# A change to a kernel

A Trainium2 kernel in raw Bass. Each change is traced through the code before it is run; then its result is given, and at the end why.

## The inputs

From the reference program:

~~~python
kernel_name = 'mk_conv_seq_d2_conv_nchw64_d1e6c0'
~~~

The reference program's inputs, by name, type and shape:

~~~text
x: float32 [16, 64, 128, 128]
L0_conv_lpf: float32 [7]
L1_conv_fg_w1: float32 [16, 64]
L1_conv_fg_w2: float32 [64, 16]
L1_conv_q_w: float32 [64, 64]
L1_conv_q_b: float32 [64]
L1_conv_sr1_w: float32 [64, 64, 8, 8]
L1_conv_sr1_b: float32 [64]
L1_conv_ln1_g: float32 [64]
L1_conv_ln1_b: float32 [64]
L1_conv_kv1_w: float32 [64, 128]
L1_conv_kv1_b: float32 [128]
L1_conv_sr2_w: float32 [64, 64, 16, 16]
L1_conv_sr2_b: float32 [64]
L1_conv_ln2_g: float32 [64]
L1_conv_ln2_b: float32 [64]
L1_conv_kv2_w: float32 [64, 128]
L1_conv_kv2_b: float32 [128]
L1_conv_dw_w: float32 [64, 1, 3, 3]
L1_conv_proj_w: float32 [64, 64]
L1_conv_proj_b: float32 [64]
~~~

## The kernel

This version passes the check below. Parts that the changes do not touch are left out, as marked.

~~~python
from contextlib import ExitStack
import numpy as np
import concourse.bass as bass
from concourse import mybir
F32 = mybir.dt.float32
BF16 = mybir.dt.bfloat16
ALU = mybir.AluOpType
ACT = mybir.ActivationFunctionType
AX = mybir.AxisListType
B, C, S = 16, 64, 128
NPIX = S * S
HALF = NPIX // 2
RANK = NPIX // 2
KH = 65
CK = 87
STEPS = 26
WAITS = 4
ORDER = [*range(33, 65), *range(33), *range(65, 128)]
AHEAD = 2
NP = 4
CUTS = [HALF * i // NP for i in range(NP + 1)]
MIDS = [a + int(0.44 * (b - a)) for a, b in zip(CUTS, CUTS[1:])]
SIGNED = sum(b - m for m, b in zip(MIDS, CUTS[1:]))
REMW = np.array([61, 62, 63, 64, 65, 66, 125, 126, 127])
REMY = np.array([128, 129, 130, 131, 132, 256, 257, 258, 259, 260])
BIG = 1.0e30
SMALL = {}
_off = 0
for _n, _w in (("ident", 128), ("pair", 128), ("ones64", 64), ("cdft", 128), ("sdft", 128), ("nsdft", 128),
               ("fdft", 128), ("edft", 128), ("swap", 128), ("phalf", 128),
               ("ut", 261), ("dt", 384), ("d0", 64), ("d1", 64), ("ur", 80), ("w1", 32), ("w2", 128), ("qw", 128), ("qb", 1),
               ("sr1b", 1), ("sr2b", 1), ("ln1g", 1), ("ln1b", 1), ("ln2g", 1), ("ln2b", 1),
               ("kv1w", 128), ("kv2w", 128), ("k1b", 1), ("v1b", 1), ("k2b", 1), ("v2b", 1),
               ("dw", 9), ("pw", 128)):
    SMALL[_n] = (_off, _w)
    _off += _w
NSMALL = _off
class Queue:
    def __init__(self, sem):
        self.sem, self.count, self.ops, self.seen = sem, 0, [], {}
    def wait(self, *tokens):
        for t in tokens:
            if t is not None and self.seen.get(t[0], 0) < t[1]:
                self.seen[t[0]] = t[1]
                self.ops.append(lambda e, t=t: e.wait_ge(t[0], t[1]))
    def do(self, fn, *tokens, inc=True):
        self.wait(*tokens)
        if not inc:
            self.ops.append(fn)
            return None
        self.count += 1
        self.ops.append(lambda e: fn(e).then_inc(self.sem, 1))
        return (self.sem, self.count)
    def dma(self, sem, n, out, in_, *tokens):
        self.wait(*tokens)
        self.ops.append(lambda e: e.dma_start(out, in_).then_inc(sem, 16))
        return (sem, 16 * n)
    def run(self, e):
        for op in self.ops:
            op(e)
def program(nc, xa, xb, lev, msel, xh, small, sr1w, sr2w, restw, out, nb=B):
    ctx = ExitStack()
    with ctx:
        def sb(name, shape, dt=F32):
            return ctx.enter_context(nc.sbuf_tensor(name, shape, dt))
        def sem(name):
            return ctx.enter_context(nc.semaphore(name))
        cst = sb("cst", [128, NSMALL])
        R5 = sb("R5", [128, 2048])
        R6 = sb("R6", [128, 8192])
        R1 = sb("R1", [128, 10240])
        R2 = sb("R2", [128, 8448])
        Z = sb("Z", [128, C, S])
        R4 = sb("R4", [128, 8448])
        W = sb("Wk", [128, 3072])
# ... lines 76 to 80 left out
        KST = sb("KST", [104, 4, 320], BF16)
        identb = sb("identb", [128, 128], BF16)
        ps = ctx.enter_context(nc.psum_tensor("ps", [128, 8, 512], F32))
        def c(name, rows=128):
            o, w = SMALL[name]
            return cst[0:rows, o:o + w]
# ... lines 87 to 91 left out
        XH = [(R4, R2)[k // 4][:, o:o + 1024].rearrange("p (c w) -> p c w", c=8)
              for k, o in enumerate([0, 1024, 2048, 3072, 4352, 5376, 6400, 7424])]
        RE = R1[:, 0:C * KH].rearrange("p (c k) -> p c k", c=C)
        IM = R1[:, C * KH:2 * C * KH].rearrange("p (c k) -> p c k", c=C)
        MAG = R4[:, 0:66 * C].rearrange("p (k c) -> p k c", c=C)
        GATE = R4[:, 66 * C:132 * C].rearrange("p (k c) -> p k c", c=C)
        MAGT = R2[:, 0:33 * 128]
        HID = R2[0:32, 33 * 128:66 * 128]
        XF = R2[:, 0:S * C].rearrange("p (w c) -> p w c", c=C)
        XFT = R4[:, 0:64 * S].rearrange("p (v h) -> p v h", h=S)
        PB = R1[:, :].rearrange("p (b k n) -> p b k n", b=2, k=10)
        T1 = [W[:, 261 * i:261 * i + 261] for i in range(2)]
        Y = [W[:, 522 + 522 * i:1044 + 522 * i].rearrange("p (j n) -> p j n", j=2) for i in range(2)]
        VT = [W[:, 1566 + 261 * i:1827 + 261 * i] for i in range(2)]
        YR = [W[0:80, 2088 + 261 * i:2349 + 261 * i] for i in range(2)]
        T1R = W[0:72, 2610:2871]
        dr = R4[0:80, 7296:8320].rearrange("p (k n) -> p k n", k=8)
        XR = [W[:, 2872 + 72 * i:2944 + 72 * i].rearrange("p (g w) -> p g w", g=8) for i in range(2)]
        V = [R4[0:CK, 4224 + 1536 * i:5760 + 1536 * i].rearrange("p (i g n) -> p i g n", i=3, g=4) for i in range(2)]
        S1 = [W[:, 512 * i:512 * i + 512].rearrange("p (g k) -> p g k", g=4) for i in range(2)]
        SQR = [W[:, 1024 + 260 * i:1284 + 260 * i].rearrange("p (g k) -> p g k", g=4) for i in range(2)]
        SQI = [W[:, 1544 + 260 * i:1804 + 260 * i].rearrange("p (g k) -> p g k", g=4) for i in range(2)]
        A1 = [W[:, 512 * i:512 * i + 512].rearrange("p (g k) -> p g k", g=4) for i in range(2)]
        A2 = [W[:, 1024 + 512 * i:1536 + 512 * i].rearrange("p (g k) -> p g k", g=4) for i in range(2)]
        RR = [W[:, 2048 + 512 * i:2560 + 512 * i] for i in range(2)]
        XS, XQ, XN, KK = (R2[0:64, 320 * i:320 * i + 320] for i in range(4))
        VS = R2[0:64, 1280:1664]
        KS = R2[0:64, 1664:2144].bitcast(BF16).rearrange("p (l k) -> p l k", l=3)
        VX = R2[:, 2944:3328].rearrange("p (b k) -> p b k", b=12)
        XP = R2[:, 2944:3264]
        VP1 = R2[0:64, 2144:2468].rearrange("p (a b) -> p a b", a=18)
        VP2 = R2[0:64, 2468:2568].rearrange("p (a b) -> p a b", a=10)
        QL = R2[:, 3328:4352].bitcast(BF16)
        TAP1 = R1[:, 0:2048].rearrange("p (t o) -> p t o", o=64)
        TAP2 = R1[:, 2048:10240].rearrange("p (t o) -> p t o", o=64)
        QH = R5[:, 0:1024].bitcast(BF16)
        QM = R5[:, 1024:2048].bitcast(BF16)
        QS = [R6[0:104, 4096 * i:4096 * i + 4096].bitcast(BF16)
              .rearrange("p (h n) -> p h n", h=4) for i in range(2)]
        QS.append(R2[0:104, 4352:8448].bitcast(BF16).rearrange("p (h n) -> p h n", h=4))
        MX = [R2[:, 2576 + 16 * i:2592 + 16 * i].rearrange("p (a b) -> p a b", a=4) for i in range(2)]
        M8 = [R2[:, 2608 + 16 * i:2624 + 16 * i].bitcast(BF16).rearrange("p (a b c) -> p a b c", a=4, c=2)
              for i in range(2)]
        RD = [R2[:, 2640 + 16 * i:2656 + 16 * i].rearrange("p (a b) -> p a b", a=4) for i in range(2)]
        RX = [R2[:, 512 * i:512 * i + 512] for i in range(2)]
        MR = [W[0:8, 2560 + 256 * i:2816 + 256 * i].bitcast(BF16) for i in range(2)]
        OR = [W[:, 512 * i:512 * i + 512] for i in range(2)]
        ON = W[:, 1024:1536]
        RS = [W[:, 1536 + 512 * i:2048 + 512 * i] for i in range(2)]
# ... lines 141 to 147 left out
        sems = [sem("s_pe"), sem("s_act"), sem("s_dve"), sem("s_pool")]
        def queues():
            return [Queue(x) for x in sems] + [Queue(None)]
        def load_next(sp, it, half, *after):
            src = (xa, xb)[half][bass.ds(it, 1), :, :, :].rearrange("a c t n -> (a t) c n")
            for t in range(2):
                tok = sp.dma(s_xc[half], t + 1, xc[64 * t:64 * t + 64, 4096 * half:4096 * half + 4096], src[t, :, :], *after)
            return tok
        def load_image(sp, it, k, *after):
            xr = xh[bass.ds(it, 1), :, :].rearrange("a h n -> (a h) n")
            return sp.dma(s_xh[k], 1, XH[k].rearrange("p c w -> p (c w)"), xr[:, 1024 * k:1024 * k + 1024], *after)
        def add_median(pool, k, *after):
            return pool.do(lambda e: e.tensor_tensor(
                XH[k], XH[k], sB[:, 8 * k:8 * k + 8].unsqueeze(2).to_broadcast([128, 8, 128]), ALU.add), *after)
        def load_rest(sp, *after):
            return sp.dma(s_dr, 1, R4[0:80, 7296:8320], restw, *after)
        def median(pe, act, dve, pool, t_xc, bank, bk, after):
# ... lines 165 to 185 left out
            for k in range(STEPS):
                mid = mids[:, k % 2:k % 2 + 1]
                b = dve.do(lambda e, k=k, mid=mid: e.tensor_tensor(mid, lo, hs[:, k + 1:k + 2], ALU.add), a, a2, up)
                for i in range(NP):
                    o0, o1, o2 = CUTS[i], MIDS[i], CUTS[i + 1]
                    a = dve.do(lambda e, i=i, o0=o0, o1=o1, mid=mid: e.tensor_scalar(
                        junk[:, 0:o1 - o0], xc[:, o0:o1], mid, None, ALU.is_le, ALU.add, accum_out=cnt[:, i:i + 1]),
                        b, *t_xc, after, free, a)
                    s_ = act.do(lambda e, i=i, o1=o1, o2=o2, mid=mid: e.activation(
                        junka[:, 0:o2 - o1], xc[:, o1:o2], ACT.Sign, bias=mid, scale=-1.0,
                        accum_out=cnt[:, NP + i:NP + i + 1]), b, *t_xc, after, free, s_)
                    if i == 0 and up is not None:
                        up = dve.do(lambda e: e.tensor_tensor(hi, hi, lift, ALU.min), up)
                    yield
                pe.do(lambda e: e.matmul(P0(NP), lhsT=c("pair"), rhs=cnt[:, 0:NP], start=True, stop=False),
                      a, s_, bk[0], inc=False)
                free = p = pe.do(lambda e: e.matmul(P0(NP), lhsT=c("phalf"), rhs=cnt[:, NP:2 * NP], start=False, stop=True))
                a = bk[0] = dve.do(lambda e: e.tensor_reduce(g, P0(NP), axis=AX.X, op=ALU.add), p)
# ... lines 204 to 225 left out
            a = dve.do(lambda e: e.tensor_reduce(pm[:, 0:1], mm, axis=AX.X, op=ALU.min), a)
            sw = pe.do(lambda e: e.transpose(ps[0:1, bank, 384:512], pm[:, 0:1], c("ident")), a, bk[0])
            a = bk[0] = dve.do(lambda e: e.tensor_copy(row[:, :], ps[0:1, bank, 384:512]), sw)
            a = dve.do(lambda e: e.tensor_tensor(row[:, 0:64], row[:, 0:64], row[:, 64:128], ALU.min), a)
# ... lines 230 to 237 left out
            a = dve.do(lambda e: e.tensor_scalar(q, q, -1.0, 0.0, ALU.mult, ALU.max), a)
            a = dve.do(lambda e: e.tensor_scalar(dg, c("ident", 64)[:, 0:64], q, None, ALU.mult), a)
            yield
            p = pe.do(lambda e: e.matmul(ps[:, bank, 448:512], lhsT=ones[:, :], rhs=dg, start=True, stop=True), a, bk[0])
            bk[0] = dve.do(lambda e: e.tensor_copy(sB[:, :], ps[:, bank, 448:512]), p)
            done.append(bk[0])
        done = []
        def loop(it):
# ... lines 246 to 248 left out
            BA, BC, BT = [0], [3, 4], [5]
            fA, fC, fT, fB, fD = [None] * len(BA), [None] * len(BC), [None] * len(BT), None, None
            bk7 = [None]
            tX, tA, tB, tC, tV, tZ, tR = {}, {}, {}, {}, {}, {}, {}
            freeT, freeY, freeV, freeVT, freeYR = [None] * 2, [None] * 2, [None] * 2, [None] * 2, [None] * 2
            done.clear()
            med = median(pe, act, dve, pool, t_xc, 7, bk7, None)
            def slot(n=1):
                for _ in range(n if open_[0] else 0):
                    next(med, None)
            def rest_in(r):
                k = r % 2
                for w0, w1, o in ((61, 67, 0), (125, 128, 6)):
                    tX[r] = pool.do(lambda e, w0=w0, w1=w1, o=o: e.tensor_copy(
                        XR[k][:, :, o:o + w1 - w0], XH[r][:, :, w0:w1]), tR.get(r - 2))
            def rest_up(r):
                p = pe.do(lambda e: e.matmul(ps[0:72, 7, 0:261], lhsT=XR[r % 2].rearrange("p g w -> p (g w)"), rhs=ut,
                                             start=True, stop=True), tX[r], bk7[0])
                bk7[0] = tR[r] = dve.do(lambda e: e.tensor_copy(T1R, ps[0:72, 7, 0:261]), p, tR.get(r - 1))
            def rest_up2(r):
                p = pe.do(lambda e: e.matmul(ps[0:80, 7, 0:261], lhsT=c("ur", 72), rhs=T1R, start=True, stop=True),
                          tR[r], bk7[0])
                bk7[0] = tR[r] = act.do(lambda e: e.activation(YR[r % 2], ps[0:80, 7, 0:261], ACT.Relu, scale=4.0),
                                        p, freeYR[r % 2])
            open_ = [False]
            for n in range(C + 6):
                open_[0] = n >= WAITS
                if n % 8 == 0 and n < C:
                    rest_in(n // 8)
                if n < C:
# ... lines 279 to 284 left out
                if 0 <= m < C:
                    k, vb, x = m % 2, (m // 4) % 2, m % len(BT)
                    for i in range(3):
                        p = pe.do(lambda e, i=i, k=k, x=x: e.transpose(ps[0:CK, BT[x], 128 * i:128 * i + 128],
                                                                       VT[k][:, CK * i:CK * i + CK], c("ident")),
                                  tC[m], fT[x], inc=i == 2)
                    freeVT[k] = p
                    tV[m] = fT[x] = dve.do(lambda e, m=m, vb=vb, x=x: e.tensor_copy(
                        V[vb][:, :, m % 4, :], ps[0:CK, BT[x], 0:384].rearrange("p (i n) -> p i n", i=3)), p, freeV[vb])
                m = n - 1
                if 0 <= m < C:
# ... lines 296 to 298 left out
                    for j in range(2):
                        p = pe.do(lambda e, j=j, k=k: e.matmul(ps[:, 1 + j, 0:261], lhsT=ut[:, 128 * j:128 * j + 128],
                                                               rhs=T1[k], start=True, stop=True), tA[m], fB, inc=j == 1)
                    freeT[k] = p
                    tB[m] = fB = act.do(lambda e, k=k: e.activation(Y[k], ps[:, 1:3, 0:261], ACT.Relu, scale=4.0),
# ... lines 304 to 307 left out
                m = n - 5
                if 0 <= m < C and m % 4 == 3:
                    gq, vb = m // 4, (m // 4) % 2
                    for i in range(3):
                        p = pe.do(lambda e, i=i, vb=vb: e.matmul(ps[:, 6, :], lhsT=dt[:, i, :], rhs=V[vb][:, i, :, :],
                                                                 start=i == 0, stop=i == 2), tV[m], fD, inc=i == 2)
                    freeV[vb] = p
                    tZ[gq] = fD = dve.do(lambda e, gq=gq: e.tensor_copy(
                        Z[:, 4 * gq:4 * gq + 4, :], ps[:, 6, :].rearrange("p (g w) -> p g w", g=4)), p, (s_out, 16))
                m = n - 2
                if 0 <= m < C:
                    k, r, x = m % 2, m // 8, m % len(BC)
                    for j in range(2):
                        o = slice(64 * j, 64 * j + 64)
                        pe.do(lambda e, k=k, j=j, o=o, x=x: e.matmul(ps[o, BC[x], 0:261], lhsT=c(f"d{j}"), rhs=Y[k][:, j, :],
                                                                start=True, stop=False), tB[m], tR[r], fC[x], inc=False)
                    for j in range(2):
                        o = slice(64 * j, 64 * j + 64)
                        p = pe.do(lambda e, k=k, m=m, r=r, o=o, x=x: e.matmul(ps[o, BC[x], 0:261], lhsT=dr[:, m % 8, o], rhs=YR[r % 2],
                                                                         start=False, stop=True), inc=j == 1)
                    freeY[k] = p
                    if m % 8 == 7:
                        freeYR[r % 2] = p
                    tC[m] = fC[x] = dve.do(lambda e, k=k, x=x: e.tensor_copy(VT[k], ps[:, BC[x], 0:261]), p, freeVT[k])
                slot(1 if n % 3 else 0)
            last_of = {1: fB, 2: fB, 6: fD, **dict(zip(BA, fA)), **dict(zip(BC, fC)), **dict(zip(BT, fT))}
            f1, fr, fi = ([last_of[b], last_of[b + 1]] for b in (0, 2, 4))
            lD = last_of[6]
# ... lines 336 to 338 left out
            for n in range(17):
                slot(1)
                if n < 16:
                    k = n % 2
                    for i in range(4):
                        p = pe.do(lambda e, n=n, i=i, k=k: e.matmul(
                            ps[:, k, 128 * i:128 * i + 128], lhsT=Z[:, 4 * n + i, :], rhs=c("fdft"),
                            start=True, stop=True), tZ[n], f1[k], inc=i == 3)
                    tS[n] = f1[k] = dve.do(lambda e, k=k: e.tensor_copy(
                        S1[k], ps[:, k, :].rearrange("p (g k) -> p g k", g=4)), p, freeS[k], freeT[0], freeT[1], freeY[0], freeY[1], freeVT[0], freeVT[1])
                m = n - 1
                if m >= 0:
# ... lines 351 to 353 left out
                    pe.do(lambda e, k=k, pr=pr: e.matmul(pr, lhsT=c("cdft"), rhs=S1[k][:, :, 0:65],
                                                         start=True, stop=False), tS[m], fr[k], fi[k], inc=False)
                    p1 = pe.do(lambda e, k=k, pr=pr: e.matmul(pr[:, :, 1:64], lhsT=c("sdft"), rhs=S1[k][:, :, 65:128],
                                                              start=False, stop=True))
                    pe.do(lambda e, k=k, pi=pi: e.matmul(pi, lhsT=c("nsdft"), rhs=S1[k][:, :, 0:65],
                                                         start=True, stop=False), inc=False)
                    p2 = pe.do(lambda e, k=k, pi=pi: e.matmul(pi[:, :, 1:64], lhsT=c("cdft"), rhs=S1[k][:, :, 65:128],
                                                              start=False, stop=True))
# ... lines 362 to 375 left out
            for grp in range(9):
                k = grp % 2
                np_ = 4 if grp < 8 else 1
                for i in range(np_):
                    p = pe.do(lambda e, grp=grp, i=i, k=k: e.transpose(
                        ps[:, 5 + k, 128 * i:128 * i + 128],
                        MAG[:, 2 * (4 * grp + i):2 * (4 * grp + i) + 2, :].rearrange("p k c -> p (k c)"),
                        c("ident")), tq, mz, bk[k], inc=i == np_ - 1)
                bk[k] = dve.do(lambda e, grp=grp, np_=np_, k=k: e.tensor_copy(
                    MAGT[:, 512 * grp:512 * grp + 128 * np_], ps[:, 5 + k, 0:128 * np_]), p, freeT[0], freeT[1], tX[7])
                tT.append(bk[k])
            lT = bk
            bk = [f1[0], f1[1]]
            tH = []
            for grp in range(9):
# ... lines 391 to 394 left out
                bk[k] = act.do(lambda e, grp=grp, k=k, w=w: e.activation(HID[:, 512 * grp:512 * grp + w],
                                                                         ps[0:32, k, 0:w], ACT.Gelu), p)
                tH.append(bk[k])
                slot(1)
            lH = bk
            bk = [fr[0], fr[1]]
            tG = None
            for grp in range(9):
                k, np_ = grp % 2, 4 if grp < 8 else 1
                for i in range(np_):
                    pp = 4 * grp + i
                    p = pe.do(lambda e, pp=pp, i=i, k=k: e.matmul(
                        ps[:, 2 + k, 128 * i:128 * i + 128], lhsT=HID[:, 128 * pp:128 * pp + 128], rhs=c("w2", 32),
                        start=True, stop=True), tH[grp], bk[k], inc=i == np_ - 1)
                tG = bk[k] = act.do(lambda e, grp=grp, np_=np_, k=k: e.activation(
                    GATE[:, 8 * grp:8 * grp + 2 * np_, :].rearrange("p k c -> p (k c)"),
# ... lines 411 to 418 left out
            for n in range(18):
# ... lines 420 to 425 left out
                    a3 = pool.do(lambda e, k=k, s4=s4: e.tensor_tensor(A1[k][:, :, 65:128], IM[:, s4, 1:64],
                                                                       gt[:, s4, 1:64], ALU.mult), tG, freeA[k], tI[n])
                    a4 = pool.do(lambda e, k=k, s4=s4: e.tensor_tensor(A2[k][:, :, 65:128], RE[:, s4, 1:64],
                                                                       gt[:, s4, 1:64], ALU.mult), tR[n])
                    tP[n] = (a1, a2, a3, a4)
                    if n == 7:
                        t_w1 = sp.dma(s_w1, 1, TAP1[:, :, :], sr1w, *tP[7])
                        t_w2[1] = sp.dma(s_w2[1], 1, TAP2[:, 33:65, :], sr2w[:, 33:65, :])
                m = n - 1
                if 0 <= m < 16:
                    k = m % 2
                    for i in range(4):
                        o = ps[:, k, 128 * i:128 * i + 128]
                        pe.do(lambda e, o=o, i=i, k=k: e.matmul(o, lhsT=A1[k][:, i, :], rhs=c("cdft"),
                                                                start=True, stop=False), *tP[m], bI[k], inc=False)
                        p = pe.do(lambda e, o=o, i=i, k=k: e.matmul(o, lhsT=A2[k][:, i, :], rhs=c("sdft"),
                                                                    start=False, stop=True), inc=i == 3)
                    freeA[k] = p
                    tRR[m] = bI[k] = act.do(lambda e, k=k: e.activation(RR[k], ps[:, k, :], ACT.Copy), p, freeR[k])
                m = n - 2
                if 0 <= m:
                    k = m % 2
                    p = pe.do(lambda e, k=k: e.matmul(ps[:, 2 + k, :], lhsT=c("edft"), rhs=RR[k],
                                                      start=True, stop=True), tRR[m], bJ[k])
                    freeR[k] = p
                    slot(1)
                    tX[m] = bJ[k] = dve.do(lambda e, m=m, k=k: e.tensor_tensor(
                        XF[:, :, 4 * m:4 * m + 4].rearrange("p w g -> p g w"),
                        ps[:, 2 + k, :].rearrange("p (g w) -> p g w", g=4), Z[:, 4 * m:4 * m + 4, :], ALU.add), p)
            lJ, lI = bJ, bI
            t_w2[0] = sp.dma(s_w2[0], 1, TAP2[:, 0:33, :], sr2w[:, 0:33, :], *tP[15])
            t_w2[2] = sp.dma(s_w2[2], 1, TAP2[:, 65:128, :], sr2w[:, 65:128, :])
            for _ in med:
                pass
            bk = [lT[0], lT[0], lT[1], done[0]]
            tF = []
            for grp in range(16):
                k = grp % 4
                for i in range(4):
                    v = 4 * grp + i
                    p = pe.do(lambda e, v=v, i=i, k=k: e.transpose(
                        ps[:, 4 + k, 128 * i:128 * i + 128], XF[:, 2 * v:2 * v + 2, :].rearrange("p w c -> p (w c)"),
                        c("ident")), tX[15], bk[k], inc=i == 3)
                o = XFT[:, 4 * grp:4 * grp + 4, :]
                src = ps[:, 4 + k, :].rearrange("p (v h) -> p v h", h=S)
                if k % 2:
                    bk[k] = act.do(lambda e, o=o, src=src: e.activation(o, src, ACT.Copy), p, a2, a4, tX[15])
                else:
                    bk[k] = dve.do(lambda e, o=o, src=src: e.tensor_copy(o, src), p, a2, a4, tX[15])
            lF = bk[2:4]
            NU = 8
            b6, b7 = lF[0], lF[1]
            tL, tN, tE, tQm, tU, tMD, tR1, tM8 = {}, {}, {}, {}, {}, {}, {}, {}
            freeU, freeP, freeOR, freeRS, freeMX, freeM8, freeON, freeRD = {}, [None] * 2, [None] * 2, [None] * 2, \
                [None] * 2, [None] * 2, None, [None] * 2
            oo, _ = SMALL["qw"]
            def stage(g, j):
                nonlocal b6
                v0, o = 16 * g + 4 * j, 512 * j
                p = pe.do(lambda e: e.matmul(ps[:, 6, :], lhsT=c("qw"), rhs=XFT[:, v0:v0 + 4, :], start=True, stop=True),
                          b6, lF[0], lF[1])
                gone = [tL[u][0] for u in (2 * g - 2, 2 * g - 1) if u >= 0]
                a = act.do(lambda e: e.activation(QH[:, o:o + 512], ps[:, 6, :], ACT.Identity, bias=c("qb")),
                           p, p1, *gone)
                r = RS[j % 2]
                a = b6 = dve.do(lambda e: e.scalar_tensor_tensor(r, ps[:, 6, :], c("qb"), QH[:, o:o + 512],
                                                                 ALU.add, ALU.subtract), a, freeRS[j % 2])
                a = pool.do(lambda e: e.tensor_copy(QM[:, o:o + 512], r), a, *gone)
                freeRS[j % 2] = pool.do(lambda e: e.tensor_tensor(QL[:, o:o + 512], r, QM[:, o:o + 512], ALU.subtract), a)
                tQm[g] = freeRS[j % 2]
            def load_unit(u, a=0, b=24):
                g, par, k = u // 2, u % 2, u % 3
                for n in range(a, b):
                    r, h = n // 4, n % 4
                    r0 = 64 * par + 16 * h
                    t_ = sp.dma(s_qs[k], 24 * (u // 3) + n + 1, QS[k][16 * r:16 * r + 16, h, :],
                                (QH, QH, QH, QM, QM, QL)[r][r0:r0 + 16, :], tQm[g], freeU.get(u - 3))
                tL[u] = (t_,)
            def maxima(u, s4, i):
                t = 4 * u + s4
                k, h0, blk_, bq = t % 2, 2 * (i % 2), i // 2, i % 2
                for r in range(2):
                    q = QS[u % 3][0:96, h0 + r, 512 * s4 + 128 * blk_:512 * s4 + 128 * blk_ + 128]
                    p = pe.do(lambda e, q=q, r=r: e.matmul(ps[:, 2 + 2 * bq + r, 0:320], lhsT=q, rhs=KST[0:96, h0 + r, :],
                                                           start=True, stop=True),
                              tL[u][0], tK, bM[bq], inc=r == 1)
                bM[bq] = dve.do(lambda e: e.tensor_reduce(MX[k][:, blk_, h0:h0 + 2],
                                                          ps[:, 2 + 2 * bq:4 + 2 * bq, 0:320], axis=AX.X, op=ALU.max), p)
            def split_max(u, s4):
                t = 4 * u + s4
                k = t % 2
                a = dve.do(lambda e: e.tensor_copy(M8[k][:, :, :, 0], MX[k]), *bM, freeM8[k])
                tM8[t] = dve.do(lambda e: e.tensor_tensor(M8[k][:, :, :, 1], MX[k], M8[k][:, :, :, 0], ALU.subtract), a)
            def lay_max(u, s4):
                nonlocal b6
                t = 4 * u + s4
                k, a = t % 2, tM8[t]
                pb = ps[:, 6, 0:256].bitcast(BF16)
                for i in range(4):
                    p = pe.do(lambda e, i=i: e.transpose(pb[0:8, 128 * i:128 * i + 128],
                                                         M8[k][:, i, :, :].rearrange("p a b -> p (a b)"), identb[:, :]),
                              a, b6, inc=i == 3)
                freeM8[k] = p
                a = b6 = act.do(lambda e: e.activation(MR[k], pb[0:8, :], ACT.Copy), p, tN.get(t - 2))
                n = 4 * (t // 2)
                for h in range(4):
                    n += 1
                    tN[t] = sp.dma(s_m[k], n, QS[u % 3][96:104, h, 512 * s4:512 * s4 + 512], MR[k], a, freeU.get(u - 3))
            def scores(t, w):
                u, s4, k, g2 = t // 4, t % 4, t % 2, w % 2
                if w < 8:
                    h, c0 = w // 2, 128 * (w % 2)
                    p = pe.do(lambda e: e.matmul(ps[:, g2, :], lhsT=KST[:, h, c0:c0 + 128],
                                                 rhs=QS[u % 3][:, h, 512 * s4:512 * s4 + 512], start=True, stop=True),
                              tN[t], tL[u][0], bS[g2])
                else:
                    for r in range(2):
                        h = 2 * (w - 8) + r
                        p = pe.do(lambda e, h=h, r=r: e.matmul(
                            ps[64 * r:64 * r + 64, g2, :], lhsT=KST[:, h, 256:320],
                            rhs=QS[u % 3][:, h, 512 * s4:512 * s4 + 512], start=True, stop=True), bS[g2], inc=r == 1)
                if w == 9:
                    freeU[u] = p
                tE[t] = bS[g2] = act.do(lambda e: e.activation(PB[:, k, w, :], ps[:, g2, :], ACT.Exp),
                                        p, freeP[k])
            def weigh(t, i):
                nonlocal b7
                k = t % 2
                for h in range(4):
                    src = 2 * h + i if i < 2 else 8 + h // 2
                    p = pe.do(lambda e, h=h, src=src: e.matmul(
                        ps[32 * h:32 * h + 32, 7, :], lhsT=VX[:, 4 * i + h, :], rhs=PB[:, k, src, :],
                        start=i == 0, stop=i == 2), tE[t], b7, tV, inc=i == 2 and h == 3)
                if i == 2:
                    freeP[k] = p
                    tU[t] = b7 = act.do(lambda e: e.activation(OR[k], ps[:, 7, :], ACT.Copy), p, freeOR[k])
            def denominators(t):
                nonlocal b6
                k = t % 2
                for i in range(4):
                    p = pe.do(lambda e, i=i: e.transpose(ps[:, 6, 128 * i:128 * i + 128], OR[k][:, 128 * i:128 * i + 128],
                                                         c("ident")), tU[t], b6, inc=i == 3)
                b6 = dve.do(lambda e: e.reciprocal(
                    RD[k], ps[:, 6, :].rearrange("p (a h d) -> p a h d", a=4, h=4)[:, :, :, 16]), p, tR1.get(t - 2))
                tR1[t] = pool.do(lambda e: e.tensor_copy(
                    RX[k].rearrange("p (a h d) -> p a h d", a=4, h=4), RD[k].unsqueeze(3).to_broadcast([128, 4, 4, 32])),
                    b6, freeRD[k], tK)
            def normalise(t):
                nonlocal b6
                k = t % 2
                for i in range(4):
                    p = pe.do(lambda e, i=i: e.transpose(ps[:, 6, 128 * i:128 * i + 128], RX[k][:, 128 * i:128 * i + 128],
                                                         c("ident")), tR1[t], b6, inc=i == 3)
                freeRD[k] = p
                freeOR[k] = tMD[t] = b6 = dve.do(lambda e: e.tensor_tensor(ON, OR[k], ps[:, 6, :], ALU.mult), p, freeON)
            def project_out(t):
                nonlocal b6, freeON
                u, s4 = t // 4, t % 4
                w0 = 2 * (16 * (u // 2) + 4 * s4) + u % 2
                for i in range(4):
                    p = pe.do(lambda e, i=i: e.matmul(ps[:, 6, 128 * i:128 * i + 128], lhsT=ON[:, 128 * i:128 * i + 128],
                                                      rhs=c("pw"), start=True, stop=True), tMD[t], b6, inc=i == 3)
                freeON = p
                zz = Z[:, :, w0:w0 + 7:2].rearrange("p c w -> p w c")
                b6 = dve.do(lambda e: e.tensor_tensor(
                    zz, ps[:, 6, :].rearrange("p (w c) -> p w c", w=4)[:, :, 0:64], zz, ALU.add), p)
                return b6
            def conv1():
                for n in range(32):
                    i, j, r = n // 4, n % 4, 64 * (n % 2)
                    p = pe.do(lambda e, n=n, i=i, j=j, r=r: e.matmul(
                        ps[r:r + 64, 0, 0:256].rearrange("p (a b) -> p a b", a=16), lhsT=TAP1[:, n, :],
                        rhs=XFT[:, j::4, i::8], start=n < 2, stop=n >= 30), *lF, lI[0], t_w1, inc=n == 31)
                return p
            def conv2(part):
                for x in range(32 * part, 32 * part + 32):
                    n = ORDER[x]
                    i, j, r = n // 8, n % 8, 64 * (x % 2)
                    p = pe.do(lambda e, n=n, i=i, j=j, r=r, x=x: e.matmul(
                        ps[r:r + 64, 1, 0:64].rearrange("p (a b) -> p a b", a=8), lhsT=TAP2[:, n, :],
                        rhs=XFT[:, j::8, i::16], start=x < 2, stop=x >= 126), lI[1],
                        t_w2[0 if n < 33 else 1 if n < 65 else 2], inc=x == 127)
                return p
            stage(0, 0)
# ... lines 610 to 632 left out
                b = dve.do(lambda e, s0=s0, s1=s1, n=n: e.tensor_scalar(
                    XN[:, s0:s1], XN[:, s0:s1], c(f"ln{n}g", 64), c(f"ln{n}b", 64), ALU.mult, ALU.add), a)
            tap = {}
            for i, (s0, s1, n, vp, w) in enumerate(segs):
                o, _ = SMALL[f"kv{n}w"]
                p = pe.do(lambda e, s0=s0, s1=s1, o=o, i=i: e.matmul(ps[0:64, 4 * i, s0:s1], lhsT=cst[0:64, o:o + 64],
                                                                rhs=XN[:, s0:s1], start=True, stop=True), b)
                a = dve.do(lambda e, s0=s0, s1=s1, n=n, i=i: e.tensor_scalar(
                    KK[:, s0:s1], ps[0:64, 4 * i, s0:s1], c(f"k{n}b", 64), 0.25, ALU.add, ALU.mult), p)
            for i, (s0, s1, n, vp, w) in enumerate(segs):
                o, _ = SMALL[f"kv{n}w"]
                p = pe.do(lambda e, s0=s0, s1=s1, o=o, i=i: e.matmul(ps[0:64, 4 * i + 1, s0:s1], lhsT=cst[0:64, o + 64:o + 128],
                                                                rhs=XN[:, s0:s1], start=True, stop=True), b)
                tap[i] = act.do(lambda e, s0=s0, s1=s1, n=n, vp=vp, w=w, i=i: e.activation(
                    vp[:, 1:w + 1, 1:w + 1], ps[0:64, 4 * i + 1, s0:s1].rearrange("p (a b) -> p a b", a=w),
                    ACT.Identity, bias=c(f"v{n}b", 64)), p, vz)
            a = dve.do(lambda e: e.tensor_copy(KS[:, 0, :], KK), a)
            a1 = dve.do(lambda e: e.tensor_tensor(XQ, KK, KS[:, 0, :], ALU.subtract), a)
            a = dve.do(lambda e: e.tensor_copy(KS[:, 1, :], XQ), a1)
            a = dve.do(lambda e: e.tensor_tensor(KS[:, 2, :], XQ, KS[:, 1, :], ALU.subtract), a)
            fK = [a, a]
            for h in range(4):
                for l in range(3):
                    p = pe.do(lambda e, h=h, l=l: e.matmul(ps[0:96, h % 2, 0:320], lhsT=selk[:, l, h, :],
                                                           rhs=KS[:, l, :], start=l == 0, stop=l == 2),
                              a, tap[1], fK[h % 2], inc=l == 2)
                tK = fK[h % 2] = act.do(lambda e, h=h: e.activation(KST[0:96, h, :], ps[0:96, h % 2, 0:320], ACT.Copy), p)
            for i, (s0, s1, n, vp, w) in enumerate(segs):
                dst = VS[:, 0:256] if n == "1" else VS[:, 256:320]
                dst = dst.rearrange("p (a b) -> p a b", a=w)
                o9, _ = SMALL["dw"]
                av, before = tap[i], [tap[1], tap[1]]
                for t9 in range(9):
                    dx, dy = t9 // 3, t9 % 3
                    sc = cst[0:64, o9 + 3 * dy + dx:o9 + 3 * dy + dx + 1]
                    win = vp[:, dx:dx + w, dy:dy + w]
                    part = (XS, XN)[t9 % 2][:, 0:w * w].rearrange("p (a b) -> p a b", a=w) if t9 else dst
                    m = pool.do(lambda e, part=part, win=win, sc=sc: e.tensor_scalar(part, win, sc, None, ALU.mult),
                                before[t9 % 2], av if t9 == 0 else None)
                    if t9:
                        m = before[t9 % 2] = pool.do(lambda e, dst=dst, part=part: e.tensor_tensor(dst, dst, part, ALU.add),
                                                     m, av)
                    av = m
            av = pool.do(lambda e: e.tensor_copy(VS[:, 320:384], VS[:, 256:320]), av)
            pe.wait(tK, (dve.sem, dve.count))
            bS, bM = [None, None], [None, None]
            for s4 in range(AHEAD):
                for i in range(8):
                    maxima(0, s4, i)
                split_max(0, s4)
                lay_max(0, s4)
            for i in range(3):
                p = pe.do(lambda e, i=i: e.transpose(ps[:, 7, 64 * i:64 * i + 64], VS[:, 128 * i:128 * i + 128],
                                                     c("ident", 64)[:, 0:64]), av, b7, inc=i == 2)
            a0 = [dve.do(lambda e: e.memset(VX[:, 0:8, 16:32], 1.0)), dve.do(lambda e: e.memset(VX[:, 8:12, :], 0.0)),
                  dve.do(lambda e: e.memset(VX[:, 0:8, 0:16], 0.0))]
            for r in range(2):
                a0.append(dve.do(lambda e, r=r: e.memset(VX[64 * r:64 * r + 64, 8 + r:12:2, 16:32], 1.0), *a0))
            for i in range(2):
                dve.do(lambda e, i=i: e.tensor_copy(
                    VX[:, 4 * i:4 * i + 4, 0:16], ps[:, 7, 64 * i:64 * i + 64].rearrange("p (h d) -> p h d", h=4)), p, *a0)
            for r in range(2):
                tV = dve.do(lambda e, r=r: e.tensor_copy(
                    VX[64 * r:64 * r + 64, 8 + r:12:2, 0:16],
                    ps[64 * r:64 * r + 64, 7, 128:192].rearrange("p (h d) -> p h d", h=4)[:, r::2, :]))
            b7 = tV
            load_unit(1)
            last, late, tH = None, None, {}
            NT = 4 * NU
            for t in range(NT + 2):
                u, s4 = t // 4, t % 4
                nu, ns = (t + AHEAD) // 4, (t + AHEAD) % 4
                live, prev, done2 = t < NT, 0 <= t - 1 < NT, t >= 2
                todo = [lambda i=i: maxima(nu, ns, i) for i in range(8)] if nu < NU and live else []
                stages = u // 2 + 1 if live and u % 2 == 0 and s4 in (1, 2) and u // 2 + 1 < 4 else 0
                def some():
                    if todo:
                        todo.pop(0)()
                for w in range(10):
                    if live:
                        scores(t, w)
                    if w == 0 and late:
                        split_max(*late)
                    if w < 8:
                        some()
                    if w == 1 and prev:
                        weigh(t - 1, 0)
                    if w == 1 and late:
                        lay_max(*late)
                    if w == 2 and done2:
                        normalise(t - 2)
                    if w == 3 and prev:
                        weigh(t - 1, 1)
                    if w == 4 and done2:
                        last = project_out(t - 2)
                    if w == 6 and prev:
                        weigh(t - 1, 2)
                    if w in (5, 7) and stages:
                        stage(stages, 2 * s4 - 2 + (w - 5) // 2)
                    if w == 9 and prev:
                        denominators(t - 1)
                    if w == 9 and live and u == 6:
                        for k in (2 * s4, 2 * s4 + 1):
                            tH[k] = load_image(sp, it, k, tQm[3], freeU[5])
                        if s4 == 3:
                            t_dr = load_rest(sp)
                    if w == 9 and live and u == 7:
                        if s4 == 0:
                            t_a = load_next(sp, it, 0, freeU[6])
                        for k in (2 * s4, 2 * s4 + 1):
                            add_median(pool, k, tH[k], done[0])
                    if w == 9 and live:
                        if u % 2 == 0 and s4 == 3 and u + 2 < NU:
                            load_unit(u + 2, 0, 12)
                        if u % 2 and s4 == 0 and u + 1 < NU:
                            load_unit(u + 1, 12, 24)
                        if u % 2 and s4 and u + 2 < NU:
                            load_unit(u + 2, 8 * s4 - 8, 8 * s4)
                late = (nu, ns) if nu < NU and live else None
            sp.wait(t_dr, t_a, last)
            sp.ops.append(lambda e: e.sem_clear(s_out))
            sp.ops.append(lambda e: e.dma_start(ob.rearrange("a h n -> (a h) n"),
                                                Z[:, :, :].rearrange("p c w -> p (c w)")).then_inc(s_out, 16))
        def finish():
            with nc.Block() as blk:
                blk.sync(lambda e: sp.run(e))
                blk.gpsimd(lambda e: pool.run(e))
                blk.scalar(lambda e: act.run(e))
                blk.vector(lambda e: dve.run(e))
                blk.tensor(lambda e: pe.run(e))
        def clear(*more):
            for q in sems + s_xh + s_qs + s_m + s_w2 + s_xc + [s_w1, s_dr, *more]:
                nc.sync.sem_clear(q)
            nc.all_engine_barrier()
        pe, act, dve, pool, sp = queues()
        t_c = sp.dma(s_c, 1, cst[:, :], small)
        t_l = sp.dma(s_w1, 1, R2[0:64, 0:1152], lev)
        t_l2 = sp.dma(s_w2[0], 1, R2[96:104, 2000:3280], msel)
        t_xc = [load_next(sp, B - 2, 0), load_next(sp, B - 1, 1)]
        t_xh = [load_image(sp, B - 1, k) for k in range(8)]
        t_r = load_rest(sp)
        dve.do(lambda e: e.tensor_copy(selk[:, :, :, :].rearrange("p a b c -> p (a b c)"), R2[0:64, 0:1152]), t_l)
        dve.do(lambda e: e.tensor_copy(KST[96:104, :, :].rearrange("p a b -> p (a b)"), R2[96:104, 2000:3280]), t_l2)
        dve.do(lambda e: e.tensor_copy(identb[:, :], c("ident")), t_c)
        o1 = dve.do(lambda e: e.memset(ones[:, :], 1.0))
        dve.ops.append(lambda e: e.memset(st[:, 60:61], 0.0).then_inc(s_out, 16))
        pe.wait(t_c, o1)
        done.clear()
        for _ in median(pe, act, dve, pool, t_xc, 7, [None], None):
            pass
        for k in range(8):
            add_median(pool, k, t_xh[k], done[0], t_r)
        again = Queue(None)
        sp.wait(done[0])
        sp.ops.append(lambda e: e.sem_clear(s_xc[0]))
        load_next(again, B - 1, 0)
        again.wait((s_xc[0], 32))
        sp.ops.append(again.run)
        finish()
        clear(s_c)
# ... lines 793 to 798 left out
def host_layout(inp):
    g = {k[8:] if k.startswith("L") else k: np.asarray(v) for k, v in inp.items()}
    sm = np.zeros((128, NSMALL), np.float32)
    def put(name, a, r0=0):
        o, w = SMALL[name]
        sm[r0:r0 + a.shape[0], o:o + a.shape[1]] = a
    n = np.arange(128)
    ang = 2 * np.pi * np.outer(n, n) / 128
    r = 1 / np.sqrt(128.0)
    put("ident", np.eye(128))
    put("pair", (n[:, None] % 64 == n[None, :] % 64) * 1.0)
    put("ones64", np.full((64, 64), 1 / 64))
# ... lines 811 to 850 left out
    put("qb", np.tile(g["q_b"], 2).reshape(128, 1))
# ... lines 852 to 859 left out
    def taps(w, k):
        return np.ascontiguousarray(w.reshape(64, 64, k, k // 2, 2).transpose(4, 1, 2, 3, 0).reshape(128, k * k // 2, 64))
# ... lines 862 to 873 left out
def kernel(**inputs):
    import concourse.bacc as _bacc
    from concourse.bass_utils import run_bass_kernel_spmd as _run
    nc = _bacc.Bacc("TRN2", target_bir_lowering=False, num_devices=1)
    arrays = host_layout(inputs)
    args = [nc.dram_tensor(k, a.shape, F32, kind="ExternalInput").ap() for k, a in arrays.items()]
    args.append(nc.dram_tensor("out_dram", (B, S, C * S), F32, kind="ExternalOutput").ap())
    program(nc, *args)
    r = _run(nc, [arrays], core_ids=[0])
    return np.ascontiguousarray(r.results[0]["out_dram"].reshape(B, S, C, S).transpose(0, 2, 1, 3))
~~~

## The check

Each version is built for the chip and then run in the instruction-level simulator with its race detector on. The run must end, and the outputs must be finite and agree with the reference within bounds. A version can fail by a data race, a semaphore race, a deadlock, NaN or inf, wrong values, a read of memory that it has not written, or a refusal by the build. The simulator fills memory that was never written with NaN and refuses most reads of bytes that still belong to an earlier tile.

## Change 1, to the kernel above

~~~diff
--- before.py
+++ after.py
@@ -14,12 +14,12 @@
 KH = 65
 CK = 87
 STEPS = 26
-WAITS = 4
+WAITS = 6
 ORDER = [*range(33, 65), *range(33), *range(65, 128)]
 AHEAD = 2
 NP = 4
 CUTS = [HALF * i // NP for i in range(NP + 1)]
-MIDS = [a + int(0.44 * (b - a)) for a, b in zip(CUTS, CUTS[1:])]
+MIDS = [a + int(0.46 * (b - a)) for a, b in zip(CUTS, CUTS[1:])]
 SIGNED = sum(b - m for m, b in zip(MIDS, CUTS[1:]))
 REMW = np.array([61, 62, 63, 64, 65, 66, 125, 126, 127])
 REMY = np.array([128, 129, 130, 131, 132, 256, 257, 258, 259, 260])
@@ -474,6 +474,7 @@
                     bk[k] = dve.do(lambda e, o=o, src=src: e.tensor_copy(o, src), p, a2, a4, tX[15])
             lF = bk[2:4]
             NU = 8
+            tV = None
             b6, b7 = lF[0], lF[1]
             tL, tN, tE, tQm, tU, tMD, tR1, tM8 = {}, {}, {}, {}, {}, {}, {}, {}
             freeU, freeP, freeOR, freeRS, freeMX, freeM8, freeON, freeRD = {}, [None] * 2, [None] * 2, [None] * 2, \
@@ -511,6 +512,23 @@
                               tL[u][0], tK, bM[bq], inc=r == 1)
                 bM[bq] = dve.do(lambda e: e.tensor_reduce(MX[k][:, blk_, h0:h0 + 2],
                                                           ps[:, 2 + 2 * bq:4 + 2 * bq, 0:320], axis=AX.X, op=ALU.max), p)
+            def values():
+                nonlocal b7, tV
+                for i in range(3):
+                    p = pe.do(lambda e, i=i: e.transpose(ps[:, 7, 64 * i:64 * i + 64], VS[:, 128 * i:128 * i + 128],
+                                                         c("ident", 64)[:, 0:64]), av, b7, inc=i == 2)
+                a0 = [dve.do(lambda e: e.memset(VX[:, 0:8, 16:32], 1.0)), dve.do(lambda e: e.memset(VX[:, 8:12, :], 0.0)),
+                      dve.do(lambda e: e.memset(VX[:, 0:8, 0:16], 0.0))]
+                for r in range(2):
+                    a0.append(dve.do(lambda e, r=r: e.memset(VX[64 * r:64 * r + 64, 8 + r:12:2, 16:32], 1.0), *a0))
+                for i in range(2):
+                    dve.do(lambda e, i=i: e.tensor_copy(
+                        VX[:, 4 * i:4 * i + 4, 0:16], ps[:, 7, 64 * i:64 * i + 64].rearrange("p (h d) -> p h d", h=4)), p, *a0)
+                for r in range(2):
+                    tV = dve.do(lambda e, r=r: e.tensor_copy(
+                        VX[64 * r:64 * r + 64, 8 + r:12:2, 0:16],
+                        ps[64 * r:64 * r + 64, 7, 128:192].rearrange("p (h d) -> p h d", h=4)[:, r::2, :]))
+                b7 = tV
             def split_max(u, s4):
                 t = 4 * u + s4
                 k = t % 2
@@ -681,21 +699,6 @@
                     maxima(0, s4, i)
                 split_max(0, s4)
                 lay_max(0, s4)
-            for i in range(3):
-                p = pe.do(lambda e, i=i: e.transpose(ps[:, 7, 64 * i:64 * i + 64], VS[:, 128 * i:128 * i + 128],
-                                                     c("ident", 64)[:, 0:64]), av, b7, inc=i == 2)
-            a0 = [dve.do(lambda e: e.memset(VX[:, 0:8, 16:32], 1.0)), dve.do(lambda e: e.memset(VX[:, 8:12, :], 0.0)),
-                  dve.do(lambda e: e.memset(VX[:, 0:8, 0:16], 0.0))]
-            for r in range(2):
-                a0.append(dve.do(lambda e, r=r: e.memset(VX[64 * r:64 * r + 64, 8 + r:12:2, 16:32], 1.0), *a0))
-            for i in range(2):
-                dve.do(lambda e, i=i: e.tensor_copy(
-                    VX[:, 4 * i:4 * i + 4, 0:16], ps[:, 7, 64 * i:64 * i + 64].rearrange("p (h d) -> p h d", h=4)), p, *a0)
-            for r in range(2):
-                tV = dve.do(lambda e, r=r: e.tensor_copy(
-                    VX[64 * r:64 * r + 64, 8 + r:12:2, 0:16],
-                    ps[64 * r:64 * r + 64, 7, 128:192].rearrange("p (h d) -> p h d", h=4)[:, r::2, :]))
-            b7 = tV
             load_unit(1)
             last, late, tH = None, None, {}
             NT = 4 * NU
@@ -711,6 +714,8 @@
                 for w in range(10):
                     if live:
                         scores(t, w)
+                    if t == 0 and w == 8:
+                        values()
                     if w == 0 and late:
                         split_max(*late)
                     if w < 8:
@@ -719,18 +724,18 @@
                         weigh(t - 1, 0)
                     if w == 1 and late:
                         lay_max(*late)
-                    if w == 2 and done2:
-                        normalise(t - 2)
                     if w == 3 and prev:
                         weigh(t - 1, 1)
-                    if w == 4 and done2:
+                    if w == 3 and done2:
+                        normalise(t - 2)
+                    if w == 5 and done2:
                         last = project_out(t - 2)
                     if w == 6 and prev:
                         weigh(t - 1, 2)
+                    if w == 9 and prev:
+                        denominators(t - 1)
                     if w in (5, 7) and stages:
                         stage(stages, 2 * s4 - 2 + (w - 5) // 2)
-                    if w == 9 and prev:
-                        denominators(t - 1)
                     if w == 9 and live and u == 6:
                         for k in (2 * s4, 2 * s4 + 1):
                             tH[k] = load_image(sp, it, k, tQm[3], freeU[5])
~~~

### Trace

1. The hunks in order.
- `WAITS` goes 4 to 6: this changes only the `n` at which `slot()` starts to advance `med`.
- `MIDS` factor goes 0.44 to 0.46: DVE/ACT column split of `xc`, `junk`, `junka`, and `SIGNED`.
- `tV = None` is added after `NU = 8`.
- `values()` is a new closure: `VS`, `VX`, PSUM bank 7, `b7`, `tV`.
- The same block is removed from before `load_unit(1)`.
- `values()` is called at `t == 0 and w == 8`, after `scores(0, 8)`.
- `normalise(t-2)` moves from w=2 to w=3, after `weigh(t-1,1)`. `project_out(t-2)` moves from w=4 to w=5. `denominators` moves above the stage test. These touch bank 6, `b6`, `OR`, `ON`, `RX`.

2. `WAITS`. `open_[0] = n >= WAITS` drops the slots at n=4 (n%3=1) and n=5 (n%3=2). Could the median end short? `for _ in med: pass` drains it before `bk = [lT[0], lT[0], lT[1], done[0]]` reads `done[0]`. Could a shifted advance land inside a bank 7 group? The printed P0 pair (start=True, then stop=True) and its reduce sit together with no yield between them. `rest_up` and `rest_up2` write bank 7 with `bk7[0]` as a token and store the reader back. Any interleaving at a yield therefore remains chained. The question closes on the shared list `bk7`.

3. `MIDS`. `CUTS` is 0, 2048, 4096, 6144, 8192. int(0.44*2048)=901 becomes int(0.46*2048)=942. DVE covers 942 columns and ACT 1106 (formerly 1147), together 2048, so no column is skipped or counted twice. `SIGNED` goes 4588 to 4424 through its own formula. All counts are integers or halves well below 2^24, exact in fp32. `junk[:, 0:o1 - o0]` grows to 942 columns and `junka` shrinks. The declarations of `junk` and `junka`, and the use of `SIGNED`, lie in left-out lines (partly left out: median). Nothing printed shows a bound of 901, so this stays a small open risk and not a finding.

4. Name binding. `tV` starts as a dict in `loop`, used as `tV[m]` in the first phase. Those reads are token arguments evaluated immediately, before `tV = None`. `nonlocal b7, tV` needs both names bound in the enclosing function, and they are. Is anything reading `tV` as `None` where a token is needed? Only `weigh` reads it, and its first call is `weigh(0, 0)` at t=1, w=1, because `prev` is `0 <= t - 1`. `values()` ran at t=0, so `tV` holds the DVE token. `weigh` looks the name up in the same cell. `av` is also read through a cell. Its last assignment is the pool copy to `VS[:, 320:384]`, before the t loop. `p` and `a0` are local to `values`, and no printed later line reads them from outside. This closes.

5. Bank 7 around `values`. Before it, the last reader is the ACT copy of the XFT transposes, k=3: `bk[3]`, hence `lF[1]`, hence `b7`. The transposes wait `av, b7`. DVE copies wait `p, *a0`, and the last two copies follow on the same queue after those waits. `weigh(0,0)` waits `tE[0], b7, tV`, with `b7 = tV`. The token is the last of four DVE copies. The Trainium skill (PSUM page) gives ScalarE and VectorE strict FIFO queues, so the count for the last copy is reached after the earlier increments. Banks in flight at t=0 are 0-1 (scores), 2-5 (maxima) and 6 (lay_max). None is 7.

6. SBUF lifetime of the delayed block. `VS` is R2[0:64, 1280:1664] and `VX` is R2[:, 2944:3328]. Does anything issued between the old and new place write there?
- `load_unit(1)` writes `QS[1]` in R6.
- `scores(0,0..8)` writes `PB` in R1.
- `maxima(0,2,i)` writes `MX` at 2576-2608.
- Nothing on Pool is issued there.
- `load_unit(2)`, into R2 from 4352, comes at s4=3.

`XP` shares 2944:3264 with `VX`. The first three memsets carry no tokens, but they now come later in the DVE queue than before, behind the same waits (`*bM` in both `split_max` calls) plus the maxima waits. No wait before them was removed. The ones memsets wait the zero memset through `*a0`, and the copies wait all five. Every column of `VX` is covered: 0:8 halves by ones and by copies, 8:12 by zero, ones and copies.

7. Did the removed early block carry an ordering that others relied on? It made PE wait `av` (Pool) and `b7` before `scores(0,0)`. `scores` needs `KST` (`pe.wait(tK, ...)` precedes the maxima), `QS` (`tN`, `tL`) and `bS`. None comes from `av`. `Exp` into `PB` covers R1, where `TAP1` and `TAP2` were read by the conv matmuls. `Exp` waits a later PE token, and MATMULs complete in program order per the Trainium skill's TensorE page, so provided the convs were issued earlier this holds; their calls are in left-out lines, which the change does not move. The Pool scratch `XS`/`XN` lies under `RX` (R2 0:1024). The first `RX` write, `denominators(0)` at t=1, waits `b6`, which follows `tU[0]`, then `weigh`, then `tV`, then the transposes, then `av`. Cross-core Pool staleness is covered by that chain.

8. Bank 6 order, middle step t=9 (u=2, s4=1, stages=2). The sequence is lay_max w=1, normalise(7) w=3, project_out(7) w=5, stage(2,0) w=5, stage(2,1) w=7, denominators(8) w=9. Each starts with a PE write waiting `b6` and ends by setting `b6` to its reader. In `stage`, ACT reads first and the DVE read waits `a`, so the DVE token covers both. Does `weigh` between them disturb it? It uses bank 7 only.

9. Two-slot buffers after the move.
- `OR[1]` of t=7 is written at step 8 and read by normalise(7) at step 9, w=3. `OR[1]` is next written by weigh(9,2) at step 10, which waits `freeOR[1]`, already set.
- weigh(8,2) at step 9 writes `OR[0]`, waiting `freeOR[0]` from normalise(6) at step 8.
- `RX[1]` is read by normalise(7) and rewritten by denominators(9) at step 10, waiting `freeRD[1]`.
- `ON` is written at w=3 waiting `freeON` of project_out(6), and read at w=5 under `tMD[7]`.

All close.

10. Last trips. At t=32 `prev` holds: weigh(31,*), normalise(30), project_out(30), denominators(31). At t=33 `prev` is false and `done2` true: normalise(31) uses `tR1[31]`, project_out(31) sets `last`, and `sp.wait(t_dr, t_a, last)` guards the store. The move of `denominators` above the stage test changes nothing, since w=9 is not in (5, 7).

11. Deadlock. Every token in moved or new code was returned by an operation recorded earlier, so waits point backward in one recording order and cannot form a cycle. At t=0, `values` makes PE wait on Pool's `av`, whose inputs are `tap[0]` and `tap[1]`, recorded earlier. DMA counts `s_m`, `s_qs` and `s_xc` are untouched.

12. Weighing. No fault was found in printed lines. The riskiest new access is `weigh(0,0)` reading `VX` and writing bank 7 after the delayed fill, closed by `tE[t], b7, tV` with `b7 = tV`. The leftover doubt is the unseen width of `junk`. The forecast is a pass.

Verdict before the run: it passes the check (chance of passing: 91 in 100).

### Result

The version passed the check.

## Why change 1 passed

A near version failed with a data race:

~~~text
RaceCondition: Single-core race (core 0)
WRITE(R2) without proper synchronization with prior op READ(R2) which is Pool instruction #209, but this WRITE is only synchronized with Pool instructions through #204.
Prior Instruction I-1971 :  PL TensorCopy wait:S[s_act]>=327 out=[dt.float32@R2_set:[[8448, 128], [1, 512]]] in=[dt.float32@R2_set+2640:[[8448, 128], [1, 16], [0, 32]]]  update:S[s_pool]++1
Current Instruction I-4990 : DVE Reciprocal wait:S[s_pe]>=520 out=[dt.float32@R2_set+2640:[[8448, 128], [1, 16]]] in=[dt.float32@ps_set+3088:[[4096, 128], [32, 16]]]  update:S[s_dve]++1
~~~

From that version to this one:

~~~diff
--- before.py
+++ after.py
@@ -737,6 +737,4 @@
                     if w in (5, 7) and stages:
                         stage(stages, 2 * s4 - 2 + (w - 5) // 2)
-                    if w == 9 and prev:
-                        denominators(t - 1)
                     if w == 9 and live and u == 6:
                         for k in (2 * s4, 2 * s4 + 1):
~~~

The tight spot is bank 6 and its helper buffers at w=9, where the change moves `denominators(t - 1)` above the stage test. `RD[k]` has one writer, the DVE reciprocal, and one reader, the Pool `tensor_copy` that returns `tR1[t]`. The reciprocal waits `p, tR1.get(t - 2)`. With one call per tile, the previous reader of `RD[k]` is the copy of tile t-2, so that wait covers it.

The near version kept both calls, so each tile ran `denominators` twice. The second reciprocal for a tile writes the same `RD[k]` that the first call's Pool copy reads, yet its only Pool wait is on tile t-2, or on no Pool token when `tR1.get(t - 2)` is None; its other wait, `p`, follows the first reciprocal through `b6` but not that Pool copy. The message fits: a Pool TensorCopy reads R2+2640, which is `RD[0]`, and a DVE Reciprocal writes R2+2640 with a wait on `s_pe` alone, synchronized through Pool #204 and not #209. The tile is likely t=0.

Deleting the duplicate restores one write per tile. The deciding rule, that a write must be ordered after an earlier read on another engine, comes from the message; the one-call assumption is in the code. The moved `values()` is safe because `weigh` waits `tE[t], b7, tV`.

On a chip. No chip run of this version is shown, and a pass in the simulator leaves that open.

The trace in hindsight. The forecast was right. Steps 8 and 9 decided the reordering by following `b6`, `OR`, `RX` and `ON`; steps 4 to 6 decided the delayed `VX` fill. Step 9 omitted `RD`, the buffer of the near version's race; its wait `tR1.get(t - 2)` holds with one call per tile. Step 10 did treat the move as a single call.

Step 3 rested on left-out lines for the widths of `junk` and `junka` and the use of `SIGNED`; the pass settles that in the simulator. Step 7 rested on the unprinted calls of `conv1` and `conv2`, which the change does not move.

To carry over. When a call is moved in a software-pipelined loop, check that the old call is gone and that each buffer's wait, here `tR1.get(t - 2)` for `RD[k]`, still covers the reader just before the write.
